# A change to a kernel

A Trainium2 kernel in raw Bass. Each change is traced through the code before it is run; then its result is given, and at the end why.

## The inputs

From the reference program:

~~~python
kernel_name = 'mk_flamingo_gated_d1_seqx_r2_4460f4'
~~~

The reference program's inputs, by name, type and shape:

~~~text
x: float32 [4, 1024, 512]
ctx_1024: float32 [4, 1024, 512]
g_xattn: float32 [1]
g_ffn: float32 [1]
L0_ffn_w_gate: float32 [1536, 512]
L0_ffn_w_up: float32 [1536, 512]
L0_ffn_w_down: float32 [512, 1536]
~~~

## The kernel

This version passes the check below. Parts that the changes do not touch are left out, as marked.

~~~python
from contextlib import ExitStack
import concourse.bass as bass
import numpy as np
from concourse import mybir
ALU = mybir.AluOpType
ACT = mybir.ActivationFunctionType
AX = mybir.AxisListType
F32 = mybir.dt.float32
F16 = mybir.dt.float16
I16 = mybir.dt.int16
U16 = mybir.dt.uint16
B, T, H, NH, HD, I = 4, 1024, 512, 16, 32, 1536
N = B * T
NT = N // 128
OT = I // 128
CC = H // 128
NCH = N // 512
# ... lines 18 to 20 left out
QPOW, KPOW = 2.0 ** -5, 2.0 ** -6
NQ = B * NH // 4
NHALF = 2 * NQ
LEAD = 2
# ... lines 25 to 33 stand in the diff
    for b, steps in enumerate(STAT_STEPS):
        for i, g in enumerate(steps):
            jobs.setdefault(g - 4, []).append(("load", 8 * b + 8 + i))
            jobs.setdefault(g, []).append(("stat", 8 * b + 8 + i))
# ... lines 38 to 40 left out
def gate_weight_jobs():
# ... lines 42 to 44 left out
    for k in range(OT):
# ... lines 46 to 55 left out
    for k in range(OT):
        g, g1, g2 = (8 * k + (8 if k >= first else 0) for first in (3, 2, 1))
# ... lines 58 to 66 left out
def other_weight_jobs():
# ... lines 68 to 70 left out
    for m, u in ((1, 0), (2, 22)):
        for k in range(OT):
# ... lines 73 to 77 left out
        for k in range(OT):
# ... lines 79 to 85 left out
class Step:
    def __init__(self, g):
# ... lines 88 to 111 left out
        if 0 <= p and p + 2 < NQ and w in (0, 2, 6, 8, 10, 14):
            k = (0, 2, 6, 8, 10, 14).index(w)
# ... lines 114 to 128 left out
        last, inside = hf == NHALF - 1, self.inside and hf < NHALF - 1
        self.sum = (hf, s // 2) if last and s % 2 == 1 else (hf, {1: 0, 4: 2, 7: 1}[s]) if inside and s % 3 == 1 else None
# ... lines 131 to 136 left out
        elif last and s in (3, 5, 7):
# ... lines 138 to 155 left out
def all_steps():
# ... lines 157 to 160 left out
    for i, st in enumerate(steps):
# ... lines 162 to 164 left out
    for b, p in enumerate(DEVIATION_GROUPS):
# ... lines 166 to 171 left out
def x_tile(u, lag):
    cp, i = u // OT, u % OT - lag
# ... lines 174 to 185 left out
UNIT = {use: n for n, use in enumerate(UNIT_USES)}
# ... lines 187 to 206 left out
ALL_ORDER = ("w0", "x_row", "w1", "w2", "g_row", "s_row", "h_row", "u_row", "o_row")
BY_TENSOR = ("x_row", "u_row", "o_row")
# ... lines 209 to 214 left out
class Arena:
    def __init__(self, nc):
        self.nc, self.at, self.end = nc, (nc.sbuf_base + 63) // 64 * 64, nc.sbuf_usable_end // 64 * 64
    def __call__(self, name, shape, dt):
        size = int(np.prod(shape[1:])) * {F32: 4, F16: 2, I16: 2, U16: 2}[dt]
        t = self.nc.alloc_sbuf_tensor_at(name, shape, dt, offset=self.at)
        self.at += (size + 63) // 64 * 64
        assert self.at <= self.end, (name, self.at, self.end)
        return t
class Kernel:
    def __init__(self, nc, ctx, x, ctx_in, gx, gf, wg, wu, wd, cos_d, sin_d, id_d, bias_d, out):
# ... lines 226 to 228 left out
        self.xr = x.rearrange("b (i p) c -> b p i c", p=128)
        self.cr = ctx_in.rearrange("b (i p) c -> b p i c", p=128)
        self.x_rows = x.rearrange("b t c -> (b t) c")
        self.out_rows = out.rearrange("b t c -> (b t) c")
# ... lines 233 to 238 stand in the diff
        self.quad = quad = [ctx.enter_context(nc.psum_tensor(f"quad{i}", [128, 1024], F32)) for i in range(4)]
        self.score = [quad[2][:, 0:512], quad[2][:, 512:1024]]
        self.num, self.den = quad[3][:, 0:512], quad[3][:, 512:1024]
        A = Arena(nc)
# ... lines 243 to 247 left out
        self.mv1 = A("mv1", [128, NT, 2], F32)
        self.mv2 = A("mv2", [128, NT, 2], F32)
        self.rs1 = A("rs1", [128, NT], F32)
        self.nm1 = A("nm1", [128, NT], F32)
        self.rs2 = A("rs2", [128, NT], F32)
        self.nwt = [A(f"nwt{i}", [128, 8], F32) for i in range(4)]
        self.ymax = A("ymax", [128, NT], F32)
        self.red = A("red", [128, 12], F32)
        self.spread = A("spread", [128, 32], F32)
        self.column = A("column", [128, 128], F32)
# ... lines 258 to 264 stand in the diff
        self.tops = A("tops", [128, 1], F32)
        self.topq = A("topq", [128, 1], U16)
        start = A.at
        self.cos = A("cos", [128, 8, HD], F32)
# ... lines 269 to 271 left out
        self.reach = A("reach", [128, NT, 2], F32)
# ... lines 273 to 277 left out
        self.bias = nc.alloc_sbuf_tensor_at("bias", [32, T], F32, offset=A.at - 2 * 8192)
# ... lines 279 to 283 left out
        x2s_at = A.at
# ... lines 285 to 296 left out
        x_and_w = A.at
        self.xl = [A(f"xl{i}", [128, H], F32) for i in range(NXL)]
        A.at = x_and_w
# ... lines 300 to 302 left out
        early = A.at
        self.wi = A("wi", [128, 512], I16)
# ... lines 305 to 307 left out
        self.S = [A(f"S{i}", [128, 8, 4, 4, HD], F16) for i in range(2)]
# ... lines 309 to 311 left out
        gq_at = A.end - 2 * OT * N
        self.gq = nc.alloc_sbuf_tensor_at("gq", [128, OT, N], I16, offset=gq_at)
        A.at = early
        self.Wg = [A(f"Wg{i}", [128, CC, I], F16) for i in range(2)]
        self.xf = [A(f"xf{i}", [128, H], F32) for i in range(NXF)]
# ... lines 317 to 322 stand in the diff
        self.Wu = [[A(f"Wu{i}{j}", [128, CC, 128], F16) for j in range(2)] for i in range(2)]
        gt_at = A.at
        self.gt = [A(f"gt{i}", [128, GW], F32) for i in range(NGT)]
        self.sgm = [A(f"sgm{i}", [128, GW], F32) for i in range(NSG)]
        self.sgq = [A(f"sgq{i}", [128, GW], U16) for i in range(NSG)]
        self.ident16 = A("ident16", [128, 128], F16)
        assert A.at <= gq_at
        A.at = gt_at
# ... lines 331 to 348 stand in the diff
        self.d_cg = [sem(f"d_cg{i}") for i in range(4)]
        self.d_xg = [sem(f"d_xg{i}") for i in range(4)]
        self.d_xl = [sem(f"d_xl{i}") for i in range(NXL)]
        self.d_st = [[sem(f"d_st{i}{j}") for j in range(2)] for i in range(2)]
        self.d_crow = [sem(f"d_crow{i}") for i in range(2)]
        self.d_x2s = sem("d_x2s")
        self.d_xl2 = [sem(f"d_xl2{i}") for i in range(2)]
        self.d_acc = [sem(f"d_acc{i}") for i in range(2)]
        self.d_wl = [sem(f"d_wl{i}") for i in range(NWL)]
# ... lines 358 to 368 stand in the diff
        self.pe_score, self.pe_pv, self.pe_den = sem("pe_score"), sem("pe_pv"), sem("pe_den")
        self.pe_tden, self.pe_tnum = sem("pe_tden"), sem("pe_tnum")
        self.pe_prj, self.pe_down, self.pe_all = sem("pe_prj"), sem("pe_down"), sem("pe_all")
        self.a_tg, self.a_bias = sem("a_tg"), sem("a_bias")
# ... lines 373 to 375 left out
        self.a_xhi, self.a_ev, self.a_gq = sem("a_xhi"), sem("a_ev"), sem("a_gq")
        self.a_sig, self.a_top, self.a_uabs = sem("a_sig"), sem("a_top"), sem("a_uabs")
        self.a_pab, self.a_uq, self.a_oh = sem("a_pab"), sem("a_uq"), sem("a_oh")
# ... lines 379 to 384 left out
        self.v_mx, self.v_sgq, self.v_top, self.v_gmax = sem("v_mx"), sem("v_sgq"), sem("v_top"), sem("v_gmax")
        self.v_g2, self.v_q, self.v_pab, self.v_pmax = sem("v_g2"), sem("v_q"), sem("v_pab"), sem("v_pmax")
        self.v_oq, self.v_ol, self.v_out, self.v_all = sem("v_oq"), sem("v_ol"), sem("v_out"), sem("v_all")
# ... lines 388 to 395 left out
    def bank(self, use, half):
        return self.quad[UNIT[use] % 2][:, 512 * half:512 * half + 512]
# ... lines 398 to 411 left out
    def turned_x(self, i):
        return self.quad[i][:, :].rearrange("c (j t) -> c j t", t=128)
    def all_bank(self, name):
        return self.quad[2 if name == "x_row" else 0][:, 0:128]
# ... lines 416 to 431 left out
def columns(p):
    return p // 4, slice(128 * (p % 4), 128 * (p % 4) + 128)
QS = {n: k for k, n in enumerate(
    ("sx", "rx", "fg", "fu", "gv", "sg", "gr", "rg", "f2", "g2v", "s2", "g2r", "r2",
     "uv", "su", "ur", "ru", "fo", "ov", "so", "orr", "ro", "fin"))}
Q_OPS = ("x_row", "x_s", "x_r", "fg", "fu",
         "g_row", "g_v", "g_s", "g_r0", "g_r", "f2", "s_row",
         "h_row", "h_v", "h_s", "h_r0", "h_r",
# ... lines 440 to 461 stand in the diff
    if ch + 1 == NCH or ch == 0 and i > 0:
        return range(0)
    return range(OT, 2 * OT) if ch == 0 else range(OT * (ch + 1) + 3 * i, OT * (ch + 1) + 3 * i + 3)
def sync_program(e, K):
# ... lines 466 to 480 left out
        tile, sem, _ = K.x_row_buffer(n)
        e.dma_start(tile[:, :], K.x_rows[128 * n:128 * n + 128, :]).then_inc(sem, 16)
    def load_stack(p, w, half):
# ... lines 484 to 493 left out
        rows = slice(4 * half, 4 * half + 4)
        dst = (K.QA, K.KA)[w][p % 2][:, rows, :, :].rearrange("c i h t -> c (i h) t")
        e.dma_start_transpose(dst, K.S[w][:, rows, :, :, :].rearrange("t i h n d -> t (i h n d)")).then_inc(K.d_st[w][half], 16)
# ... lines 497 to 514 left out
    def store_weight(m, n):
        for i in range(2):
            src = K.wh[n % 2][i][:, :]
            if m < 2:
                dst = K.wt_d[m][i][128 * n:128 * n + 128, :]
            else:
                dst = K.wt_d[m][i][128 * (n // 3):128 * (n // 3) + 128, 512 * (n % 3):512 * (n % 3) + 512]
# ... lines 522 to 527 left out
            e.dma_start(dst, src).then_inc(K.d_wh[n % 2][i], 16)
    def load_x(n):
        if n >= NXF:
# ... lines 531 to 537 stand in the diff
    e.dma_start(K.cos[:, :, :], K.cos_d).then_inc(K.d_cs, 16)
    e.dma_start(K.sin[:, :, :], K.sin_d).then_inc(K.d_cs, 16)
    for n in range(4):
# ... lines 541 to 555 left out
    for st in STEPS:
# ... lines 557 to 572 left out
        if st.ffn_loads:
# ... lines 574 to 582 left out
            for n in range(NXF):
# ... lines 584 to 591 left out
                load_weight(*job[1:])
            if job[0] == "wstore":
                store_weight(*job[1:])
# ... lines 595 to 601 stand in the diff
            e.wait_ge(K.pe_prj, 36)
            for h in range(2):
                for i in range(2):
                    e.wait_ge(K.d_wh[h][i], 16 * 12)
        if ot >= 2:
            e.wait_ge(K.pe_prj, 48 + 4 * (ot - 2) + 4)
# ... lines 608 to 612 left out
    for cp in range(4):
        for ot in range(OT):
# ... lines 615 to 621 left out
            store_projection((ot, cp), K.gate_d)
# ... lines 623 to 626 left out
    def load_gate(n):
        cp, ot = n % 4, n // 4
        k = 12 * cp + ot
# ... lines 630 to 636 stand in the diff
            for h in range(2):
                for i in range(2):
# ... lines 639 to 644 stand in the diff
        if ot + 1 < OT:
# ... lines 646 to 702 stand in the diff
        e.wait_ge(K.d_out[k], 16 * len(range(k, NT, NXR)))
def tensor_program(e, K):
    ident = K.ident[:, :]
# ... lines 706 to 746 left out
    before = None
    for st in STEPS:
# ... lines 749 to 772 left out
        if st.out is not None:
            hf = st.out
            for half, src, sem, done in ((0, K.denT, K.a_den, K.pe_tden), (1, K.numT, K.a_num, K.pe_tnum)):
# ... lines 776 to 778 left out
                for i in range(4):
                    mm = e.transpose(ps[:, 128 * i:128 * i + 128], src[:, 128 * i:128 * i + 128], ident)
# ... lines 781 to 783 left out
        before = st
    def project(k, W, cp, h):
        z = k % 4
        c0 = 1024 * cp + 512 * h
        if h == 0 and k >= 4:
            e.wait_ge(K.a_ev, k - 3)
        if k < 48 and k % OT == 0:
            for j in range(NXS):
                e.wait_ge(K.d_xt[j], 16 * (c0 // 512) + 16)
# ... lines 793 to 799 stand in the diff
        e.transpose(K.all_bank(name), K.column[:, :], ident).then_inc(K.pe_all, 1)
    def warm(W, count):
        for n in range(count):
            e.matmul(K.quad[3][:, 0:512], W[:, 0, 0:128], W[:, 1, 0:512], start=True, stop=True)
# ... lines 804 to 809 left out
    for i, n in enumerate(BY_PE):
# ... lines 811 to 813 left out
        for j in range(2 * CC):
            mm = e.matmul(K.quad[i][:, 128 * j:128 * j + 128], K.xs[n % NXS][:, 128 * j:128 * j + 128], K.ident16[:, :], start=True, stop=True)
        mm.then_inc(K.pe_turn, 1)
    warm(K.Wg[0], 4)
    gate_tiles = [(cp, ot) for cp in range(4) for ot in range(OT)]
    halves = [(t, h) for h in range(2) for t in gate_tiles[:4]] + [(t, h) for t in gate_tiles[4:] for h in range(2)]
    for (cp, ot), h in halves:
        project(12 * cp + ot, lambda part, c: K.Wg[part][:, c, 128 * ot:128 * ot + 128], cp, h)
    for ot in range(OT):
        e.wait_ge(K.d_Wu[ot % 2], 32 * (ot // 2) + 32)
# ... lines 824 to 830 stand in the diff
    warm(K.Wd[0], 12)
    def down(ch, i, ot):
        n = 4 * ch + i
        k, z = ch % 2, n % 8
        ps = K.quad[z // 2][:, 512 * (z % 2):512 * (z % 2) + 512]
        sl = slice(128 * i, 128 * i + 128)
# ... lines 837 to 844 stand in the diff
    for ot in range(OT):
        for i in range(4):
            down(0, i, ot)
    for ch in range(1, NCH):
        for i in range(4):
            for ot in range(OT):
                down(ch, i, ot)
def scalar_program(e, K):
    def normalize(p, first, last):
        b = p // 4
        for i in range(first, last):
# ... lines 856 to 866 left out
            e.activation(K.xn[:, i, :], K.xg[p % 4][:, i, :], ACT.Identity, scale=K.rs1[:, n:n + 1], bias=K.nm1[:, n:n + 1]).then_inc(K.a_xn, 1)
    def key_bias(p):
# ... lines 869 to 875 left out
        e.activation(K.S[1][:, :, :, 3, 0:4], K.biasT[:, :, :, 4 * g:4 * g + 4].rearrange("t i n h -> t i h n"), ACT.Copy).then_inc(K.a_kb, 1)
    def high_part(p, w, half):
# ... lines 878 to 886 left out
        rows = slice(4 * half, 4 * half + 4)
        src = K.t1[w][:, rows, :].rearrange("t i (h d) -> t (i h) d", d=HD).unsqueeze(2).to_broadcast([128, 16, 2, HD])
        dst = K.S[w][:, rows, :, :, :].rearrange("t i h n d -> t (i h) n d")
        dst = dst[:, :, 0:3:2, :] if w else dst[:, :, 0:2, :]
        e.activation(dst, src, ACT.Copy).then_inc(K.a_hi, 1)
    def copy_part(p, w, half):
# ... lines 893 to 895 left out
        e.activation(K.bank(use, 0), K.t1[w][:, 4 * half:4 * half + 4, :].rearrange("t i c -> t (i c)"), ACT.Copy).then_inc(K.a_cp, 1)
    def exponent(hf, kt, h):
# ... lines 898 to 910 left out
        e.activation(K.Pb[pb][:, h, :], K.score[h % 2], ACT.Exp, scale=SCALE / (QPOW * KPOW)).then_inc(K.a_exp, 1)
    def high_weight(m, n, src):
# ... lines 913 to 915 left out
        e.activation(K.wh[n % 2][0][:, :], src, ACT.Copy).then_inc(K.a_wh, 1)
    e.wait_ge(K.pe_bias, 1)
    e.activation(K.biasT[:, :, 0:2, :], K.score[0][:, 0:256].rearrange("t (i n h) -> t i n h", n=2, h=16), ACT.Copy).then_inc(K.a_bias, 1)
# ... lines 919 to 927 left out
    for st in STEPS:
# ... lines 929 to 931 left out
        if st.num_out is not None:
# ... lines 933 to 938 left out
            e.activation(K.numT[:, :], K.num, ACT.Copy, scale=K.tg[:, 0:1]).then_inc(K.a_num, 1)
        if st.den_out is not None:
# ... lines 941 to 944 left out
            e.activation(K.denT[:, :], K.den, ACT.Copy).then_inc(K.a_den, 1)
# ... lines 946 to 954 left out
        for job in st.side:
            if job[0] == "whigh":
                high_weight(*job[1:], K.wq[job[2] % NWQ][:, :])
            if job[0] == "wround":
# ... lines 959 to 962 left out
                e.activation(K.wi[:, :], K.wl[k % 3][:, :], ACT.Copy).then_inc(K.a_wi, 1)
            if job[0] == "wrounded":
                m, k = job[1:]
                e.wait_ge(K.a_wi, 2 * k + 1)
                e.activation(K.wl[k % 3][:, :], K.wi[:, :], ACT.Copy).then_inc(K.a_wi, 1)
            if job[0] == "wnorm_1":
                e.wait_ge(K.v_all, ALL_NO["w0"])
                e.activation(K.wmx[:, 2:3], K.wmx[:, 1:2], ACT.Copy, scale=1.0 / 256.0).then_inc(K.a_wn, 1)
            if job[0] == "wnorm_3":
                e.wait_ge(K.v_wsc, 4)
                e.activation(K.wsc[:, :], K.wsc[:, :], ACT.Copy, scale=K.wmx[:, 3:4]).then_inc(K.a_wn, 1)
        for p, i in st.norm:
            normalize(p, i, i + 1)
    def high_x(n):
# ... lines 977 to 979 left out
        e.activation(K.xs[n % NXS][:, 0:H], K.xf[n % NXF][:, :], ACT.Copy, bias=-MAGIC).then_inc(K.a_xhi, 1)
    def evict(k):
        e.wait_ge(K.pe_prj, k + 1)
        if k >= NEV:
            e.wait_ge(K.v_mx, mx_no(k - NEV))
            e.wait_ge(K.d_ev[k % NEV], 16 * (k // NEV))
        e.activation(K.ev[k % NEV][:, :], K.quad[k % 4][:, :], ACT.Copy).then_inc(K.a_ev, 1)
    e.activation(K.ident16[:, :], K.ident[:, :], ACT.Copy).then_inc(K.a_id, 1)
    e.wait_ge(K.d_x2s, 16 * NQ)
    for n in range(8):
        if n == 4:
            e.wait_ge(K.pe_turn, 1)
            e.activation(K.x_columns(BY_PE[0]), K.turned_x(0), ACT.Copy).then_inc(K.d_xt[BY_PE[0]], 16)
        high_x(n)
    for cp in range(4):
        for ot in range(OT):
            evict(12 * cp + ot)
# ... lines 997 to 1001 left out
    sg, rg, ru = K.scalar(QS["sg"]), K.scalar(QS["rg"]), K.scalar(QS["ru"])
    def view(n):
        return K.gq[:, n // 4, GW * (n % 4):GW * (n % 4) + GW]
    def sigmoid(n, i):
        if i >= NSG:
# ... lines 1007 to 1020 stand in the diff
                    if n == 1:
                        e.wait_ge(K.v_all, ALL_NO["s_row"])
                        e.activation(K.top[:, :], K.red[:, 11:12], ACT.Copy, scale=rg).then_inc(K.a_top, 1)
# ... lines 1024 to 1062 stand in the diff
        if ch >= 2 and ot == 0:
            e.wait_ge(K.pe_down, 4 * (ch - 2) + 4)
        e.activation(K.oh[ch % 2][:, ot, :], K.oq[n % 2][:, :], ACT.Copy).then_inc(K.a_oh, 1)
    quantize_up(0)
    for n in range(len(TODO)):
        if n + 1 < len(TODO):
            quantize_up(n + 1)
        high_o(n)
def vector_program(e, K):
    def row_stats(m):
        tile, sem, count = K.x_row_buffer(m)
# ... lines 1074 to 1077 left out
    def row_max(hm, u):
# ... lines 1079 to 1086 left out
        e.tensor_reduce(cm[:, col:col + 1], K.quad[UNIT["max", hm, u] % 2][:, :], AX.X, ALU.max).then_inc(K.v_max, 1)
# ... lines 1088 to 1093 left out
    def low_part(p, w, half):
        rows = slice(4 * half, 4 * half + 4)
# ... lines 1096 to 1098 left out
        dst = K.S[w][:, rows, :, :, :].rearrange("t i h n d -> t (i h) n d")
        src = K.t1[w][:, rows, :].rearrange("t i (h d) -> t (i h) d", d=HD)
        if p > 0:
            e.wait_ge(K.a_cp, part_no(p - 1, w, half))
# ... lines 1103 to 1109 stand in the diff
    for i in range(2):
        e.memset(K.cm[i][:, :], 0.0).then_inc(K.v_cm, 1)
    e.memset(K.S[0][:, :, :, 3, :], QPOW * KPOW).then_inc(K.v_aux, 1)
    e.memset(K.S[1][:, :, :, 3, :], -1.0).then_inc(K.v_aux, 1)
# ... lines 1114 to 1118 left out
    def first_rotation(src, t1, rows, base):
        n = rows.stop - rows.start
        v = src[:, rows, :].rearrange("p i (h d) -> p i h d", d=HD)
# ... lines 1122 to 1139 left out
    first_rotation(K.cg[1], K.t1[1], slice(0, 8), 0)
    e.wait_ge(K.a_xn, 4)
    first_rotation(K.xn, K.t1[0], slice(0, 4), 4)
# ... lines 1143 to 1146 left out
    def everywhere(out, column, name):
        if name in BY_TENSOR:
            e.tensor_reduce(K.column[:, :], column.to_broadcast([128, 128]).unsqueeze(2), AX.X, ALU.max).then_inc(K.v_all, 1)
            e.wait_ge(K.pe_all, BY_TENSOR.index(name) + 1)
            e.tensor_reduce(out, K.all_bank(name), AX.X, ALU.max).then_inc(K.v_all, 1)
            return
        n = ALL_NO[name] - 9
        e.tensor_reduce(K.spread[:, :], column.to_broadcast([128, 32]).unsqueeze(2), AX.X, ALU.max).then_inc(K.v_all, 1)
# ... lines 1155 to 1158 left out
        for i in range(4):
            e.tensor_reduce(out[32 * i:32 * i + 32, :], K.turned[:, :], AX.X, ALU.max).then_inc(K.v_all, 1)
    def weight_now(job):
        what, m = job[:2]
        wm = K.wmx
        if what == "wmax":
# ... lines 1165 to 1169 left out
            e.tensor_reduce(K.wsc[:, 16 * k:16 * k + 16], K.wl[z][:, :].rearrange("p (b e) -> p b e", e=32), AX.X, ALU.max,
                            apply_absolute_value=True).then_inc(K.v_wmax, 1)
        elif what == "wscale" and m > 0:
# ... lines 1173 to 1176 left out
            e.tensor_reduce(wm[:, 4 * m:4 * m + 1], K.wsc[:, :], AX.X, ALU.max).then_inc(K.v_wsc, 1)
        elif what == "wscale_r":
            e.wait_ge(K.g_wsc, 2)
            e.tensor_reduce(K.wsc[:, :], K.wpair[:, :, :], AX.X, ALU.max).then_inc(K.v_wsc, 1)
        elif what == "wscale_i":
            e.wait_ge(K.v_wsc, 1)
            e.reciprocal(K.wrc[:, :], K.wsc[:, :]).then_inc(K.v_wsc, 1)
            e.tensor_reduce(wm[:, 0:1], K.wsc[:, :], AX.X, ALU.max).then_inc(K.v_wsc, 1)
# ... lines 1185 to 1197 left out
    def low_weight(m, k, src):
# ... lines 1199 to 1202 left out
        e.tensor_tensor(K.wh[h][1][:, :], src, K.wh[h][0][:, :], ALU.subtract).then_inc(K.v_wl, 1)
# ... lines 1204 to 1211 left out
    def aggregate(b):
# ... lines 1213 to 1215 left out
        e.tensor_reduce(K.ya[b][0], K.rmx[:, :, :], AX.X, ALU.max).then_inc(K.v_mv2, 1)
        e.tensor_reduce(K.ya[b][1], K.rmn[:, :, :], AX.X, ALU.min).then_inc(K.v_mv2, 1)
    def stats_no(p):
        return 12 * p + 12
    for st in STEPS:
# ... lines 1221 to 1250 left out
        if st.ffn_loads:
            for n in range(NXF):
# ... lines 1253 to 1258 left out
        if st.sum is not None and st.hf == NHALF - 1:
            n = st.sum[1]
# ... lines 1261 to 1263 left out
        if st.stats is not None:
            p, qc, part = st.stats
            g, c = p % 4, slice(4 * qc, 4 * qc + 4)
# ... lines 1267 to 1273 left out
            else:
                o, op = (K.rmx, ALU.max) if part == 1 else (K.rmn, ALU.min)
                e.tensor_reduce(o[:, c, g], K.x2s[:, c, :], AX.X, op).then_inc(K.v_st2, 1)
# ... lines 1277 to 1281 left out
    sc = {n: K.scalar(k) for n, k in QS.items()}
    def global_max(src, name):
        k = 2 * ("x_row", "g_row", "h_row", "u_row", "o_row", "s_row").index(name)
        e.tensor_reduce(K.red[:, k:k + 1], src, AX.X, ALU.max).then_inc(K.v_q, 1)
        e.wait_ge(K.v_q, Q_NO[name])
        everywhere(K.red[:, k + 1:k + 2], K.red[:, k:k + 1], name)
        e.wait_ge(K.v_all, ALL_NO[name])
        return K.red[:, k + 1:k + 2]
    def quant_scale(b, f, names, ops):
        v, s, r0, r = (sc[n] for n in names)
# ... lines 1292 to 1298 left out
    c = slice(8 * (B - 1), 8 * B)
# ... lines 1300 to 1304 left out
    e.tensor_reduce(K.mxt[:, 0:NT], K.reach[:, :, :], AX.X, ALU.max).then_inc(K.v_ymax, 1)
    e.wait_ge(K.v_ymax, 1)
    e.wait_ge(K.g_r2, r2_no(B - 1))
    e.tensor_tensor(K.ymax[:, :], K.mxt[:, 0:NT], K.rs2[:, :], ALU.mult).then_inc(K.v_ymax, 1)
    e.wait_ge(K.v_ymax, 2)
    b0 = global_max(K.ymax[:, :], "x_row")
    e.tensor_scalar(sc["sx"], b0, 1.0 / QMAX, 1e-12, ALU.mult, ALU.max).then_inc(K.v_q, 1)
    e.wait_ge(K.v_q, Q_NO["x_s"])
    e.reciprocal(sc["rx"], sc["sx"]).then_inc(K.v_q, 1)
    e.tensor_tensor(sc["fg"], sc["sx"], K.wmx[:, 2:3], ALU.mult).then_inc(K.v_q, 1)
    def quant_x(n):
# ... lines 1316 to 1318 left out
        e.tensor_scalar(K.xf[n % NXF][:, :], K.xf[n % NXF][:, :], sc["rx"], MAGIC, ALU.mult, ALU.add).then_inc(K.v_xq, 1)
    def low_x(n):
# ... lines 1321 to 1324 left out
        e.scalar_tensor_tensor(xs[:, H:2 * H], K.xf[n % NXF][:, :], MAGIC, xs[:, 0:H], ALU.subtract, ALU.subtract).then_inc(K.v_xlo, 1)
    def largest(k, col):
        e.wait_ge(K.a_ev, k + 1)
        e.tensor_reduce(K.mxt[:, col:col + 1], K.ev[k % NEV][:, :], AX.X, ALU.max, apply_absolute_value=True).then_inc(K.v_mx, 1)
    def highest(k, col):
        e.tensor_reduce(K.mxs[:, col:col + 1], K.ev[k % NEV][:, :], AX.X, ALU.max).then_inc(K.v_mx, 1)
# ... lines 1331 to 1338 left out
    for cp in range(4):
        for ot in range(OT):
            u = 12 * cp + ot
            largest(u, 4 * ot + cp)
# ... lines 1343 to 1351 left out
                elif job[0] == "wround":
                    round_weight(*job[1:])
                else:
                    weight_now(job)
# ... lines 1356 to 1362 stand in the diff
    global_max(K.mxs[:, :], "s_row")
    def view(n):
        return K.gq[:, n // 4, GW * (n % 4):GW * (n % 4) + GW]
    def round_sigmoid(n, i):
        e.wait_ge(K.a_sig, i + 1)
        e.tensor_scalar(K.sgq[n % NSG][:, :], K.sgm[n % NSG][:, :], 65536.0, 65535.0, ALU.mult, ALU.min).then_inc(K.v_sgq, 1)
# ... lines 1369 to 1378 stand in the diff
                    round_sigmoid(n, n)
                    e.wait_ge(K.v_sgq, n + 1)
                    e.tensor_tensor_reduce(out=K.sgm[k][:, :], in0=view(n), in1=K.sgq[k][:, :], scale=-1.0, scalar=0.0, op0=ALU.mult,
                                           op1=ALU.max, accum_out=K.mxg[:, n:n + 1]).then_inc(K.v_gmax, 1)
                else:
                    if n == 48:
# ... lines 1385 to 1389 left out
                        e.wait_ge(K.v_gmax, 48)
                        b2 = global_max(K.mxg[:, :], "h_row")
                        e.wait_ge(K.v_q, Q_NO["f2"])
# ... lines 1393 to 1423 stand in the diff
    quant_scale(bo, sc["fo"], ("ov", "so", "orr", "ro"), ("o_v", "o_s", "o_r0"))
    e.tensor_scalar(sc["fin"], sc["so"], K.wmx[:, 10:11], K.tg[:, 1:2], ALU.mult, ALU.mult).then_inc(K.v_q, 1)
    e.wait_ge(K.v_q, Q_NO["fin"])
    def make_oq(n):
        ch, ot = TODO[n]
        e.wait_ge(K.a_uq, n + 1)
# ... lines 1430 to 1436 stand in the diff
        e.tensor_tensor(K.ol[ch % 2][:, ot, :], K.oq[n % 2][:, :], K.oh[ch % 2][:, ot, :], ALU.subtract).then_inc(K.v_ol, 1)
    def make_o(n):
        if n == 0:
            make_oq(0)
        if n + 1 < len(TODO):
            make_oq(n + 1)
        low_o(n)
    for n in range(OT):
        make_o(n)
    for ch in range(NCH):
        for i in range(4):
            m = 4 * ch + i
            for n in operands_beside(ch, i):
                make_o(n)
            z = m % 8
            ps = K.quad[z // 2][:, 512 * (z % 2):512 * (z % 2) + 512]
            xr = K.xr2[m % NXR][:, :]
            e.wait_ge(K.pe_down, m + 1)
            e.wait_ge(K.d_xr[m % NXR], 16 * (m // NXR) + 16)
            e.scalar_tensor_tensor(xr, ps, sc["fin"], xr, ALU.mult, ALU.add).then_inc(K.v_out, 1)
def gpsimd_program(e, K):
    cb = K.cos[:, :, :].unsqueeze(2).to_broadcast([128, 8, 4, HD])
    sb = K.sin[:, :, :].unsqueeze(2).to_broadcast([128, 8, 4, HD])
    def rope(p, w, part):
        src = K.cg[(p + 1) % 4] if w else K.xn
        v = src[:, :, :].rearrange("p i (h d) -> p i h d", d=HD)
# ... lines 1463 to 1511 left out
    def deviation_1(first, last, base):
        c = slice(first, last)
        w = [t[:, 0:last - first] for t in K.nwt]
        if base == 0:
            e.wait_ge(K.g_half, 6)
        if first == 20:
            e.wait_ge(K.g_r2, R2)
        e.wait_ge(K.v_mv1, last)
        deviation(K.nwt, K.mv1[:, c, 1], K.rs1[:, c], K.g_r1, base)
        step_of(K.rs1[:, c], K.rs1[:, c], K.twice[:, 0:last - first], ALU.mult, K.g_r1, base + 8)
        step_of(w[0], K.mv1[:, c, 0], K.rs1[:, c], ALU.mult, K.g_r1, base + 9)
        step_of(K.nm1[:, c], w[0], K.minus[:, 0:last - first], ALU.mult, K.g_r1, base + 10)
    def deviation_2(b):
        c = slice(8 * b, 8 * b + 8)
# ... lines 1526 to 1531 left out
    def weight(job):
# ... lines 1533 to 1544 left out
        elif job[0] == "wscaled":
            m, k = job[1:]
            blk = K.wl[K.w_buffer(m, 12 + k)[0]][:, :].rearrange("p (b e) -> p b e", e=32)
            scale = K.wsc[:, 16 * k:16 * k + 16].unsqueeze(2).to_broadcast([128, 16, 32])
# ... lines 1549 to 1561 left out
            e.tensor_tensor(K.wq[k % NWQ][:, :].rearrange("p (b e) -> p b e", e=32), blk, scale, ALU.mult).then_inc(K.g_wq, 1)
# ... lines 1563 to 1568 left out
    def second_queries():
        rows = slice(4, 8)
# ... lines 1571 to 1584 left out
    for st in STEPS:
# ... lines 1586 to 1605 left out
        if st.sum is not None and st.hf < NHALF - 1:
            hf, n = st.sum
# ... lines 1608 to 1611 left out
    for half in range(2):
        c = slice(8 * (B - 1) + 4 * half, 8 * (B - 1) + 4 * half + 4)
# ... lines 1614 to 1620 left out
        K = Kernel(nc, ctx, x, ctx_in, gx, gf, wg, wu, wd, cos_d, sin_d, id_d, bias_d, out)
# ... lines 1622 to 1638 left out
def constants():
# ... lines 1640 to 1647 left out
    part = lambda a: (a.astype(np.float32).view(np.uint32) & np.uint32(0xFFFFF000)).view(np.float32)
# ... lines 1649 to 1652 left out
def kernel(**inputs):
# ... lines 1654 to 1660 left out
    for name, a in {**given, **constants()}.items():
        arrays[f"in_{name}_dram"] = a
        args.append(nc.dram_tensor(f"in_{name}_dram", a.shape, _mybir.dt.from_np(a.dtype), kind="ExternalInput").ap())
    args.append(nc.dram_tensor("out_0_dram", (B, T, H), _mybir.dt.float32, kind="ExternalOutput").ap())
# ... lines 1665 to 1667 left out
~~~

## The check

Each version is built for the chip and then run in the instruction-level simulator with its race detector on. The run must end, and the outputs must be finite and agree with the reference within bounds. A version can fail by a data race, a semaphore race, a deadlock, NaN or inf, wrong values, a read of memory that it has not written, or a refusal by the build. The simulator fills memory that was never written with NaN and refuses most reads of bytes that still belong to an earlier tile.

## Change 1, to the kernel above

~~~diff
--- before.py
+++ after.py
@@ -25,9 +25,9 @@
 NXL, NWL, NWQ, NP = 7, 4, 2, 6
 NXF, NXS, NEV, GW = 8, 4, 3, 1024
 NGT, NSG = 3, 2
-NUF, NUQ, NXR = 4, 3, 3
-LATE = 8
-NUA, NPA, AHEAD = 6, 12, 6
+NUW, NUD, NUQ, NXR = 4, 5, 3, 3
+LATE = 4
+NUA = 4
 STAT_STEPS = ((2, 3, 10, 11, 18, 19, 26, 27), tuple(range(35, 99, 8)), tuple(range(99, 163, 8)))
 def layer_norm_jobs():
     jobs = {}
@@ -233,6 +233,7 @@
         self.x2_d = nc.dram_tensor("x2_scratch", (N, H), F32).ap()
         self.x2r = self.x2_d.rearrange("(b i p) c -> b p i c", b=B, p=128)
         self.gate_d = nc.dram_tensor("gate_scratch", (OT, N // GW, 128, GW), F32).ap()
+        self.gated_d = nc.dram_tensor("gated_scratch", (OT, N // GW, 128, GW), I16).ap()
         self.up_d = nc.dram_tensor("up_scratch", (OT, N // GW, 128, GW), F32).ap()
         self.wt_d = [[nc.dram_tensor(f"wt{m}{j}_scratch", shape, F16).ap() for j in range(2)]
                      for m, shape in enumerate(((I, H), (I, H), (H, I)))]
@@ -258,7 +259,7 @@
         self.turned = A("turned", [32, 128], F32)
         self.qs = A("qs", [128, 24], F32)
         self.wmx = A("wmx", [128, 12], F32)
-        self.mxt = A("mxt", [128, 48], F32)
+        self.mxt = A("mxt", [128, 49], F32)
         self.mxs = A("mxs", [128, 48], F32)
         self.mxg = A("mxg", [128, 49], F32)
         self.top = A("top", [128, 1], I16)
@@ -317,6 +318,7 @@
         self.xs = [A(f"xs{i}", [128, 2 * H], F16) for i in range(NXS)]
         A.at = start
         self.x_hl = A("x_hl", [128, 2 * CC, N], F16)
+        ev_at = A.at
         self.ev = [A(f"ev{i}", [128, GW], F32) for i in range(NEV)]
         after_x = A.at
         assert after_x <= gq_at <= early
@@ -331,18 +333,23 @@
         self.Wd = [A(f"Wd{i}", [128, OT, H], F16) for i in range(2)]
         assert A.at <= gq_at
         A.at = start
-        self.uf = [A(f"uf{i}", [128, GW], F32) for i in range(NUF)]
-        self.uq = [A(f"uq{i}", [128, GW], I16) for i in range(NUQ)]
         self.oh = [A(f"oh{i}", [128, OT, 512], F16) for i in range(2)]
         self.ol = [A(f"ol{i}", [128, OT, 512], F16) for i in range(2)]
+        self.uq = [A(f"uq{i}", [128, 512], I16) for i in range(NUQ)]
         self.oq = [A(f"oq{i}", [128, 512], I16) for i in range(2)]
         self.xr2 = [A(f"xr2{i}", [128, H], F32) for i in range(NXR)]
+        assert A.at <= ev_at
+        A.at = ev_at
+        self.ud = [A(f"ud{i}", [128, 512], F32) for i in range(NUD)]
+        self.gd = [A(f"gd{i}", [128, 512], I16) for i in range(NUD)]
         assert A.at <= gt_at
+        in_words = nc.alloc_sbuf_tensor_at("x_words", [128, 2 * CC, N // 2], F32, offset=start)
+        in_shorts = nc.alloc_sbuf_tensor_at("x_shorts", [128, 2 * CC, N], I16, offset=start)
+        self.uw = [in_words[:, 4 * (i % 2):4 * (i % 2) + 4, 512 * (i // 2):512 * (i // 2) + 512] for i in range(NUW)]
+        self.uqa = [in_shorts[:, 2 * i:2 * i + 2, 2048:3072] for i in range(NUA)]
+        self.prt = [in_words[:, 4 * i:4 * i + 4, 1536:2048] for i in range(2)]
         A.at = x2s_at
         self.wl.append(A("wl3", [128, 512], F32))
-        self.prt = [self.ol[1][:, 4 * i:4 * i + 4, :].rearrange("p a n -> p (a n)").bitcast(F32) for i in range(2)]
-        self.pab = [t[:, 2 * i:2 * i + 2, :].rearrange("p a n -> p (a n)").bitcast(I16) for t in (self.ol[0], self.oh[1]) for i in range(NPA // 2)]
-        self.uqa = [self.oh[0][:, 2 * i:2 * i + 2, :].rearrange("p a n -> p (a n)").bitcast(I16) for i in range(NUA)]
         def sem(name):
             return ctx.enter_context(nc.semaphore(name))
         self.d_id, self.d_g, self.d_cs, self.d_bias = sem("d_id"), sem("d_g"), sem("d_cs"), sem("d_bias")
@@ -358,11 +365,11 @@
         self.d_wh = [[sem(f"d_wh{i}{j}") for j in range(2)] for i in range(2)]
         self.d_Wg, self.d_Wd = sem("d_Wg"), sem("d_Wd")
         self.d_Wu = [sem(f"d_Wu{i}") for i in range(2)]
-        self.d_xf = [sem(f"d_xf{i}") for i in range(NXF)]
+        self.d_rows = [sem(f"d_rows{i}") for i in range(NXF)]
         self.d_xt = [sem(f"d_xt{i}") for i in range(NXS)]
         self.d_ev = [sem(f"d_ev{i}") for i in range(NEV)]
-        self.d_gt = [sem(f"d_gt{i}") for i in range(NGT)]
-        self.d_uf = [sem(f"d_uf{i}") for i in range(NUF)]
+        self.d_gate = [sem(f"d_gate{i}") for i in range(NGT)]
+        self.d_uw = [sem(f"d_uw{i}") for i in range(NUW)]
         self.d_xr = [sem(f"d_xr{i}") for i in range(NXR)]
         self.d_out = [sem(f"d_out{i}") for i in range(NXR)]
         self.pe_bias, self.pe_max = sem("pe_bias"), sem("pe_max")
@@ -440,22 +447,28 @@
          "u_row", "u_v", "u_s", "u_r0", "u_r",
          "o_row", "fo", "o_v", "o_s", "o_r0", "o_r", "fin")
 Q_NO = {n: k + 1 for k, n in enumerate(Q_OPS)}
+GATED = (45, 46, 47) + tuple(range(45))
 def gate_plan():
     plan, done = [], 0
     for step in range(1, 49):
-        until = 48 * step // 25 if step <= 25 else 48 + (48 - LATE) * min(step - 25, 21) // 21
+        until = 2 * min(step, 46)
         plan.append(range(done, until))
         done = until
     assert done == 96 - LATE
     return plan
 GATE_PLAN = gate_plan()
-PAB_ON_ACT = [n % 4 != 3 for n in range(48)]
+def stored_in(step):
+    return [n - 48 for n in GATE_PLAN[step - 1] if n >= 48] if step > 0 else []
+def signless_in(step):
+    first, last = [max(0, min(2 * (u - 26), 38) + max(0, 2 * (u - 45))) for u in (step - 1, step)]
+    return range(first, last)
+SIGNLESS = signless_in(47).stop
+UNITS = [(45,), (46,), (47,)] + [(2 * j, 2 * j + 1) for j in range(22)] + [(44,)]
+NU = len(UNITS)
 def mx_no(k):
     return 2 * k + 2 if k < 48 else 49 + k
-def pab_no(n):
-    return sum(PAB_ON_ACT[i] == PAB_ON_ACT[n] for i in range(n + 1))
-def g2_tail():
-    return range(48 - LATE, 50 - LATE), {2 * i + 1: 50 - LATE + i for i in range(LATE - 2)}
+def gate_sem_no(n):
+    return 16 * (48 // NGT) + 16 * (n // NGT) + 16
 BY_PE = (2, 3)
 TODO = [(ch, ot) for ch in range(NCH) for ot in range(OT)]
 def operands_beside(ch, i):
@@ -531,7 +544,7 @@
             e.wait_ge(K.v_xlo, n - NXF + 1)
         if n % 8 == 0:
             e.wait_ge(K.d_x2s, 64 * (n // 8) + 64)
-        e.dma_start(K.xf[n % NXF][:, :], K.x2_d[128 * n:128 * n + 128, :]).then_inc(K.d_xf[n % NXF], 16)
+        e.dma_start(K.xf[n % NXF][:, :], K.x2_d[128 * n:128 * n + 128, :]).then_inc(K.d_rows[n % NXF], 16)
     def turn_x(n):
         e.wait_ge(K.v_xlo, n + 1)
         e.dma_start_transpose(K.x_hl[:, :, 128 * n:128 * n + 128], K.xs[n % NXS][:, :]).then_inc(K.d_xt[n % NXS], 16)
@@ -595,7 +608,7 @@
     def store_projection(n, dst_d):
         ot, cp = n
         k = (12 * cp + ot) if dst_d is K.gate_d else 48 + 4 * ot + cp
-        e.wait_ge(K.a_ev, k + 1)
+        e.wait_ge(K.a_ev, k + 1 + (k == 95))
         e.dma_start(dst_d[ot, cp, :, :], K.ev[k % NEV][:, :]).then_inc(K.d_ev[k % NEV], 16)
     def load_wu(ot):
         if ot == 0:
@@ -630,7 +643,7 @@
         e.wait_ge(K.d_ev[k % NEV], 16 * (k // NEV + 1))
         if n >= NGT:
             e.wait_ge(K.a_gq, n - NGT + 1)
-        e.dma_start(K.gt[n % NGT][:, :], K.gate_d[ot, cp, :, :]).then_inc(K.d_gt[n % NGT], 16)
+        e.dma_start(K.gt[n % NGT][:, :], K.gate_d[ot, cp, :, :]).then_inc(K.d_gate[n % NGT], 16)
     def load_wd(part, j):
         if part == j == 0:
             e.wait_ge(K.a_gq, 48)
@@ -639,6 +652,31 @@
                     e.wait_ge(K.d_wh[h][i], 16 * 18)
         rows = slice(128 * j, 128 * j + 128)
         e.dma_start_transpose(K.Wd[part][:, :, rows], K.wt_d[2][part][rows, :]).then_inc(K.d_Wd, 16)
+    def store_gated(n):
+        t = GATED[n]
+        if n >= NGT:
+            e.wait_ge(K.d_gate[n % NGT], gate_sem_no(n - NGT))
+        e.wait_ge(K.v_g2, n + 1)
+        e.dma_start(K.gated_d[t // 4, t % 4, :, :], K.gq[:, t // 4, GW * (t % 4):GW * (t % 4) + GW]).then_inc(K.d_gate[n % NGT], 16)
+    def load_product(j):
+        i = j + 3
+        if j < NUW:
+            e.wait_ge(K.pe_prj, 93 + j // 2)
+        else:
+            e.wait_ge(K.a_uabs, i - NUW + 1)
+        for k, t in enumerate(UNITS[i]):
+            n = 48 + t
+            e.wait_ge(K.d_ev[n % NEV], 16 * (n // NEV + 1))
+            dst = K.uw[j % NUW][:, 2 * k:2 * k + 2, :]
+            e.dma_start(dst, K.up_d[t // 4, t % 4, :, :].rearrange("p (a w) -> p a w", w=512)).then_inc(K.d_uw[j % NUW], 16)
+    def load_o(n):
+        ch, ot = TODO[n]
+        if n >= NUD:
+            e.wait_ge(K.a_uq, n - NUD + 1)
+            e.wait_ge(K.v_oq, n - NUD + 1)
+        c = 512 * (ch % 2)
+        e.dma_start(K.ud[n % NUD][:, :], K.up_d[ot, ch // 2, :, c:c + 512]).then_inc(K.d_rows[n % NUD], 16)
+        e.dma_start(K.gd[n % NUD][:, :], K.gated_d[ot, ch // 2, :, c:c + 512]).then_inc(K.d_rows[n % NUD], 16)
     load_gate(0)
     load_gate(1)
     for ot in range(OT):
@@ -646,57 +684,47 @@
             load_wu(ot + 1)
         for cp in range(4):
             store_projection((ot, cp), K.up_d)
+            if ot == OT - 1 and cp < 2:
+                load_product(2 * cp)
+                load_product(2 * cp + 1)
             for n in GATE_PLAN[4 * ot + cp]:
                 if n + 2 < 48:
                     load_gate(n + 2)
+            for n in stored_in(4 * ot + cp):
+                store_gated(n)
             if cp == 1 and ot >= 8:
                 load_wd(0, ot - 8)
-    uf_uses = [0]
-    def load_up(ot, cp, sl, w):
-        n = uf_uses[0]
-        uf_uses[0] += 1
-        if n >= NUF:
-            if n - NUF < 48:
-                e.wait_ge(K.a_uabs, n - NUF + 1)
-            else:
-                e.wait_ge(K.a_uq, n - NUF - 48 + 1)
-        e.dma_start(K.uf[n % NUF][:, 0:w], K.up_d[ot, cp, :, sl]).then_inc(K.d_uf[n % NUF], 16)
-    def load_product(n):
-        load_up(n // 4, n % 4, slice(0, GW), GW)
-    def load_o(n):
-        ch, ot = TODO[n]
-        load_up(ot, ch // 2, slice(512 * (ch % 2), 512 * (ch % 2) + 512), 512)
     def load_xr(n):
         if n >= NXR:
             e.wait_ge(K.d_out[n % NXR], 16 * (n // NXR))
         e.dma_start(K.xr2[n % NXR][:, :], K.x2_d[128 * n:128 * n + 128, :]).then_inc(K.d_xr[n % NXR], 16)
+    for n in stored_in(47) + stored_in(48):
+        store_gated(n)
+    for j in range(NUW, NU - 3):
+        load_product(j)
+        if j == NUW + 1:
+            for n in range(48 - LATE, 48):
+                store_gated(n)
+        if j in (8, 11, 14, 17):
+            load_wd(1, j // 3 - 2)
     for k in range(NEV):
         e.wait_ge(K.d_ev[k], 16 * 32)
-    e.wait_ge(K.pe_prj, 96)
-    for n in range(NUF - 1):
-        load_product(n)
-    for n in range(48):
-        if n + NUF - 1 < 48:
-            load_product(n + NUF - 1)
-        if n in (24, 29, 34, 39):
-            if n == 24:
-                e.wait_ge(K.v_g2, 48)
-            load_wd(1, n // 5 - 4)
-    for n in range(NUF - 1):
+    for k in range(NGT):
+        e.wait_ge(K.d_gate[k], gate_sem_no(47))
+    for n in range(NUD):
         load_o(n)
+    e.wait_ge(K.v_pmax, NU)
     load_xr(0)
     for n in range(OT):
-        if n == 0:
-            load_o(NUF - 1)
-        load_o(n + NUF)
+        load_o(n + NUD)
     for ch in range(NCH):
         for i in range(4):
             m = 4 * ch + i
             if m + 1 < NT:
                 load_xr(m + 1)
             for n in operands_beside(ch, i):
-                if n + NUF < len(TODO):
-                    load_o(n + NUF)
+                if n + NUD < len(TODO):
+                    load_o(n + NUD)
             e.wait_ge(K.v_out, m + 1)
             e.dma_start(K.out_rows[128 * m:128 * m + 128, :], K.xr2[m % NXR][:, :]).then_inc(K.d_out[m % NXR], 16)
     for k in range(NXR):
@@ -793,7 +821,7 @@
         terms = [(0, c, c) for c in range(CC)] + [(0, c, CC + c) for c in range(CC)] + [(1, c, c) for c in range(CC)]
         for n, (part, c, x) in enumerate(terms):
             mm = e.matmul(K.quad[z][:, 512 * h:512 * h + 512], W(part, c), K.x_hl[:, x, c0:c0 + 512], start=n == 0, stop=n == 11)
-        if h == 1:
+        if h == 1 or k == 95:
             mm.then_inc(K.pe_prj, 1)
     def turn_column(name):
         e.wait_ge(K.v_all, ALL_NO[name] - 1)
@@ -824,7 +852,7 @@
         for cp in range(4):
             for h in range(2):
                 project(48 + 4 * ot + cp, lambda part, c: K.Wu[ot % 2][part][:, c, :], cp, h)
-    e.wait_ge(K.a_ev, 96)
+    e.wait_ge(K.a_ev, 97)
     turn_column("u_row")
     e.wait_ge(K.d_Wd, 128)
     turn_column("o_row")
@@ -837,8 +865,10 @@
         if n >= 8 and ot == 0:
             e.wait_ge(K.v_out, n - 7)
         if i == 0:
-            e.wait_ge(K.v_ol, OT * ch + ot + 1)
+            e.wait_ge(K.a_oh, OT * ch + ot + 1)
         for m, (o, r) in enumerate(((K.oh, 0), (K.ol, 0), (K.oh, 1))):
+            if i == 0 and m == 1:
+                e.wait_ge(K.v_ol, OT * ch + ot + 1)
             mm = e.matmul(ps, o[k][:, ot, sl], K.Wd[r][:, ot, :], start=ot == m == 0, stop=ot == OT - 1 and m == 2)
         if ot == OT - 1:
             mm.then_inc(K.pe_down, 1)
@@ -1007,14 +1037,28 @@
             e.wait_ge(K.v_sgq, i - NSG + 1)
             if i - NSG < 48:
                 e.wait_ge(K.v_gmax, i - NSG + 1)
-        e.activation(K.sgm[n % NSG][:, :], view(n), ACT.Sigmoid, scale=sg).then_inc(K.a_sig, 1)
+        e.activation(K.sgm[i % NSG][:, :], view(n), ACT.Sigmoid, scale=sg).then_inc(K.a_sig, 1)
+    def evict_last():
+        k = 95
+        e.wait_ge(K.v_mx, mx_no(k - NEV))
+        e.wait_ge(K.d_ev[k % NEV], 16 * (k // NEV))
+        e.wait_ge(K.pe_prj, 96)
+        e.activation(K.ev[k % NEV][:, 0:512], K.quad[k % 4][:, 0:512], ACT.Copy).then_inc(K.a_ev, 1)
+        e.wait_ge(K.pe_prj, 97)
+        e.activation(K.ev[k % NEV][:, 512:1024], K.quad[k % 4][:, 512:1024], ACT.Copy).then_inc(K.a_ev, 1)
+    def signless(n):
+        e.wait_ge(K.d_gate[n % NGT], gate_sem_no(n))
+        e.activation(view(GATED[n]), view(GATED[n]), ACT.Abs).then_inc(K.a_pab, 1)
     e.wait_ge(K.v_q, Q_NO["g_r"])
     for ot in range(OT):
         for cp in range(4):
-            evict(48 + 4 * ot + cp)
+            if (ot, cp) == (OT - 1, 3):
+                evict_last()
+            else:
+                evict(48 + 4 * ot + cp)
             for n in GATE_PLAN[4 * ot + cp]:
                 if n < 48:
-                    e.wait_ge(K.d_gt[n % NGT], 16 * (n // NGT) + 16)
+                    e.wait_ge(K.d_gate[n % NGT], 16 * (n // NGT) + 16)
                     e.activation(view(n), K.gt[n % NGT][:, :], ACT.Copy, scale=rg).then_inc(K.a_gq, 1)
                     e.wait_ge(K.a_gq, n + 1)
                     sigmoid(n, n)
@@ -1024,39 +1068,42 @@
                         e.wait_ge(K.a_top, 1)
                         e.activation(K.tops[:, :], K.top[:, :], ACT.Sigmoid, scale=sg).then_inc(K.a_top, 1)
                 else:
-                    sigmoid(n - 48, n)
-    def gate_abs(n):
-        if PAB_ON_ACT[n]:
-            e.wait_ge(K.v_g2, n + 1)
-            if n >= NPA:
-                e.wait_ge(K.v_pmax, n - NPA + 1)
-            e.activation(K.pab[n % NPA], view(n), ACT.Abs).then_inc(K.a_pab, 1)
-    first, beside = g2_tail()
-    for n in first:
-        sigmoid(n, 48 + n)
-    e.wait_ge(K.pe_prj, 96)
-    for n in range(AHEAD):
-        gate_abs(n)
+                    sigmoid(GATED[n - 48], n)
+            for n in signless_in(4 * ot + cp):
+                signless(n)
+    def up_abs(i):
+        width = len(UNITS[i])
+        if i < 3:
+            src = K.ev[(48 + UNITS[i][0]) % NEV][:, :].rearrange("p (a w) -> p a w", w=GW)
+        else:
+            e.wait_ge(K.d_uw[(i - 3) % NUW], 32 * ((i - 3) // NUW) + 16 * width)
+            src = K.uw[(i - 3) % NUW][:, 0:2 * width, :].rearrange("p (b a) w -> p b a w", a=2)
+        if i >= NUA:
+            e.wait_ge(K.v_pmax, i - NUA + 1)
+        dst = K.uqa[i % NUA][:, 0:width, :]
+        if i >= 3:
+            dst = dst.rearrange("p b (a w) -> p b a w", w=512)
+        e.activation(dst, src, ACT.Abs, scale=ru).then_inc(K.a_uabs, 1)
+    late = [(GATED[n], 48 + n) for n in range(48 - LATE, 48)]
+    sigmoid(*late[0])
+    sigmoid(*late[1])
+    e.wait_ge(K.pe_prj, 97)
+    for n in range(SIGNLESS, 48 - LATE):
+        signless(n)
     e.wait_ge(K.v_q, Q_NO["u_r"])
-    uf_uses = 0
-    for n in range(48):
-        e.wait_ge(K.d_uf[uf_uses % NUF], 16 * (uf_uses // NUF) + 16)
-        if n >= NUA:
-            e.wait_ge(K.v_pmax, n - NUA + 1)
-        e.activation(K.uqa[n % NUA], K.uf[uf_uses % NUF][:, :], ACT.Abs, scale=ru).then_inc(K.a_uabs, 1)
-        uf_uses += 1
-        if n in beside:
-            sigmoid(beside[n], 48 + beside[n])
-        if n + AHEAD < 48:
-            gate_abs(n + AHEAD)
+    for i in range(NU):
+        up_abs(i)
+        if i < 2:
+            sigmoid(*late[2 + i])
+        if 5 < i < 6 + LATE:
+            signless(48 - LATE + i - 6)
     def quantize_up(n):
-        u = 48 + n
-        e.wait_ge(K.d_uf[u % NUF], 16 * (u // NUF) + 16)
+        e.wait_ge(K.d_rows[n % NUD], 16 * (NT // NXF) + 32 * (n // NUD) + 32)
         if n >= NUQ:
             e.wait_ge(K.v_oq, n - NUQ + 1)
         else:
-            e.wait_ge(K.v_pmax, 48)
-        e.activation(K.uq[n % NUQ][:, 0:512], K.uf[u % NUF][:, 0:512], ACT.Copy, scale=ru).then_inc(K.a_uq, 1)
+            e.wait_ge(K.v_pmax, NU)
+        e.activation(K.uq[n % NUQ][:, :], K.ud[n % NUD][:, :], ACT.Copy, scale=ru).then_inc(K.a_uq, 1)
     def high_o(n):
         ch, ot = TODO[n]
         e.wait_ge(K.v_oq, n + 1)
@@ -1103,7 +1150,7 @@
             src = K.bank(("part", p, w, half), 0).rearrange("t (g d) -> t g d", d=HD)
         e.scalar_tensor_tensor(dst[:, :, 2 - w, :], src, 1.0, dst[:, :, 0, :], ALU.mult, ALU.subtract).then_inc(K.v_lo, 1)
     def centre_x(n):
-        e.wait_ge(K.d_xf[n % NXF], 16 * (n // NXF) + 16)
+        e.wait_ge(K.d_rows[n % NXF], 16 * (n // NXF) + 16)
         if n % 8 == 0:
             e.wait_ge(K.g_r2, r2_no(n // 8))
         e.tensor_scalar(K.xf[n % NXF][:, :], K.xf[n % NXF][:, :], K.mv2[:, n, 0:1], K.rs2[:, n:n + 1], ALU.subtract, ALU.mult).then_inc(K.v_xc, 1)
@@ -1356,7 +1403,7 @@
     e.wait_ge(K.v_wsc, wsc_no(1, 6))
     e.tensor_tensor(sc["fu"], sc["sx"], K.wmx[:, 6:7], ALU.mult).then_inc(K.v_q, 1)
     e.wait_ge(K.v_mx, mx_no(47))
-    bg = global_max(K.mxt[:, :], "g_row")
+    bg = global_max(K.mxt[:, 0:48], "g_row")
     e.wait_ge(K.v_q, Q_NO["fu"])
     quant_scale(bg, sc["fg"], ("gv", "sg", "gr", "rg"), ("g_v", "g_s", "g_r0"))
     e.tensor_scalar(sc["f2"], sc["sg"], 1.0 / 65536.0, None, ALU.mult).then_inc(K.v_q, 1)
@@ -1369,10 +1416,18 @@
     def gated(n):
         round_sigmoid(n, 48 + n)
         e.wait_ge(K.v_sgq, 48 + n + 1)
-        e.scalar_tensor_tensor(view(n), K.sgq[n % NSG][:, :], sc["r2"], view(n), ALU.mult, ALU.mult).then_inc(K.v_g2, 1)
+        e.scalar_tensor_tensor(view(GATED[n]), K.sgq[n % NSG][:, :], sc["r2"], view(GATED[n]), ALU.mult, ALU.mult).then_inc(K.v_g2, 1)
+    def largest_of_last():
+        ev = K.ev[95 % NEV]
+        for h in range(2):
+            e.wait_ge(K.a_ev, 96 + h)
+            e.tensor_reduce(K.mxt[:, 47 + h:48 + h], ev[:, 512 * h:512 * h + 512], AX.X, ALU.max, apply_absolute_value=True).then_inc(K.v_mx, 1)
     for ot in range(OT):
         for cp in range(4):
-            largest(48 + 4 * ot + cp, 4 * ot + cp)
+            if (ot, cp) == (OT - 1, 3):
+                largest_of_last()
+            else:
+                largest(48 + 4 * ot + cp, 4 * ot + cp)
             for n in GATE_PLAN[4 * ot + cp]:
                 if n < 48:
                     k = n % NSG
@@ -1393,31 +1448,24 @@
                         quant_scale(b2, sc["f2"], ("g2v", "s2", "g2r", "r2"), ("h_v", "h_s", "h_r0"))
                         e.wait_ge(K.v_q, Q_NO["h_r"])
                     gated(n - 48)
-    e.wait_ge(K.v_mx, mx_no(95))
+    e.wait_ge(K.v_mx, mx_no(95) + 1)
     bu = global_max(K.mxt[:, :], "u_row")
     quant_scale(bu, sc["fu"], ("uv", "su", "ur", "ru"), ("u_v", "u_s", "u_r0"))
-    first, beside = g2_tail()
-    for n in first:
+    for n in range(48 - LATE, 48):
         gated(n)
-    for n in range(48):
-        z = n % NPA
-        if n in beside:
-            gated(beside[n])
-        if PAB_ON_ACT[n]:
-            e.wait_ge(K.a_pab, pab_no(n))
-        else:
-            e.wait_ge(K.v_g2, n + 1)
-            if n >= NPA:
-                e.wait_ge(K.v_pmax, n - NPA + 1)
-            e.scalar_tensor_tensor(K.pab[z], view(n), -1.0, view(n), ALU.mult, ALU.max).then_inc(K.v_pab, 1)
-            e.wait_ge(K.v_pab, pab_no(n))
-        e.wait_ge(K.a_uabs, n + 1)
-        if n >= 2:
-            e.wait_ge(K.v_pmax, n - 1)
-        e.tensor_tensor_reduce(out=K.prt[n % 2], in0=K.uqa[n % NUA], in1=K.pab[z], scale=1.0, scalar=0.0, op0=ALU.mult,
-                               op1=ALU.max, accum_out=K.mxt[:, n:n + 1]).then_inc(K.v_pmax, 1)
-    e.wait_ge(K.v_pmax, 48)
-    bo = global_max(K.mxt[:, :], "o_row")
+    for i, unit in enumerate(UNITS):
+        t, width = unit[0], len(unit)
+        e.wait_ge(K.a_uabs, i + 1)
+        e.wait_ge(K.a_pab, GATED.index(unit[-1]) + 1)
+        if i >= 2:
+            e.wait_ge(K.v_pmax, i - 1)
+        u = K.uqa[i % NUA][:, 0:width, :].rearrange("p b (a w) -> p b a w", w=512)
+        g = K.gq[:, t // 4, GW * (t % 4):GW * (t % 4) + GW * width].rearrange("p (b a w) -> p b a w", a=2, w=512)
+        out = K.prt[i % 2][:, 0:2 * width, :].rearrange("p (b a) w -> p b a w", a=2)
+        e.tensor_tensor_reduce(out=out, in0=u, in1=g, scale=1.0, scalar=0.0, op0=ALU.mult, op1=ALU.max,
+                               accum_out=K.mxt[:, i:i + 1]).then_inc(K.v_pmax, 1)
+    e.wait_ge(K.v_pmax, NU)
+    bo = global_max(K.mxt[:, 0:NU], "o_row")
     e.wait_ge(K.v_q, Q_NO["u_s"])
     e.tensor_tensor(sc["fo"], sc["s2"], sc["su"], ALU.mult).then_inc(K.v_q, 1)
     e.wait_ge(K.v_q, Q_NO["fo"])
@@ -1430,7 +1478,7 @@
         if n >= 2:
             e.wait_ge(K.a_oh, n - 1)
             e.wait_ge(K.v_ol, n - 1)
-        e.scalar_tensor_tensor(K.oq[n % 2][:, :], K.uq[n % NUQ][:, 0:512], sc["ro"], K.gq[:, ot, 512 * ch:512 * ch + 512], ALU.mult, ALU.mult).then_inc(K.v_oq, 1)
+        e.scalar_tensor_tensor(K.oq[n % 2][:, :], K.uq[n % NUQ][:, :], sc["ro"], K.gd[n % NUD][:, :], ALU.mult, ALU.mult).then_inc(K.v_oq, 1)
     def low_o(n):
         ch, ot = TODO[n]
         e.wait_ge(K.a_oh, n + 1)
~~~

### Trace

1. Hunks in order.
   - Constants: NUW=4, NUD=5, LATE=4, NUA=4.
   - DRAM `gated_d` is added.
   - `mxt` grows to 49 columns.
   - `ev_at` is named. The `x_hl` region is re-overlaid with `uw`, `uqa`, `prt`, then `oh, ol, uq, oq, xr2`. `ud, gd` lie at `ev_at`.
   - Semaphores: `d_xf`→`d_rows`, `d_gt`→`d_gate`, `d_uf`→`d_uw`.
   - Plans: `GATED`, `GATE_PLAN`, `stored_in`, `signless_in`, `UNITS`.
   - Sync: `store_gated`, `load_product`, `load_o`, reordered tail.
   - PE: `pe_prj` gains an increment at k=95; `down` waits `a_oh`, then `v_ol`.
   - Scalar: `evict_last`, in-place `signless`, `up_abs`.
   - Vector: `GATED` order, `largest_of_last`, unit products, `gd` operand.

2. Plans. `until = 2 * min(step, 46)` ends at 92 = 96-LATE, so the assert holds. Index 24 yields (48,49) and index 45 yields (90,91); 46 and 47 are empty. `stored_in(s)` therefore gives stores 2(s-25), +1 for s=25..46. The extra call `stored_in(47) + stored_in(48)` could repeat the loop's own `stored_in(47)`, but `GATE_PLAN[46]` is empty. `signless_in`: 27→0,1; 45→36,37; 46→38,39; 47→40,41. SIGNLESS=42; then 42,43; then 44..47 at i=6..9. Each index appears once and in order, which `a_pab` counting needs. UNITS has 3+22+1=26 entries.

3. Does `uw` overwrite columns the PE still reads? `uw[0..1]` are words 0..511 of chunks 0-3 and 4-7, fp16 columns 0..1023; `uw[2..3]` are columns 1024..2047. The last readers are k=92 (cp 0) and k=93 (cp 1). `e.wait_ge(K.pe_prj, 93 + j // 2)` gives 93 for j=0,1 and 94 for j=2,3, which is exactly those finished projections. `uqa` (columns 2048..3071) and `prt` (3072..4095) are written after scalar's `e.wait_ge(K.pe_prj, 97)`, the latter through `a_uabs`. No overlap is live.

4. The split k=95. PE increments at h=0 (96) and h=1 (97). z=3: the halves are the two banks of quad[3], so the 96-stage evict reads one bank while PE writes the other. The Trainium skill's PSUM page confines collisions to the same bank and quadrant, so this pair is safe. `a_ev` ends at 97; the store waits `k + 1 + (k == 95)` = 97; PE waits 97. `v_mx`: `mx_no(95)`=144, plus one = 145, equal to 96+47+2. `mxt` columns 47 and 48 are both filled before `K.mxt[:, :]` is read; "g_row" reads only 0:48, so the unwritten column 48 is not touched early.

5. `d_gate` carries loads, then stores. Each of three semaphores gets 16 loads, 256; `gate_sem_no(0)`=272 and `gate_sem_no(47)`=512. Could a store's increment help meet a load's wait? Store 0 waits `v_g2` 1, which follows all 48 `v_gmax`, hence every scalar load wait. Store n≥3 waits for store n-3 on its own semaphore. No wait is ambiguous.

6. In-place Abs. `signless(n)` waits `gate_sem_no(n)`, so the signed copy has left `gq`; that store itself waited `v_g2` n+1. Products wait `a_pab` at `GATED.index(unit[-1]) + 1`: 1 for t=45, 5 for (0,1), 47 for (42,43), 48 for 44. The final `make_oq` reads signed `gd`, not `gq`, so signs survive.

7. Deadlock around stores. Scalar step 27 needs stores 0,1 from sync step 25, which needs vector step 24. Step 47 needs 40,41 from sync step 45, where `load_product(2)` and `(3)` need `pe_prj` 94 and the `d_ev` counts of stores issued well before. In the tail, signless 44 (after `up_abs(6)`) needs the store after `load_product(5)`, which waits `a_uabs` 5, already given. Store 44 needs `v_g2` 45; vector runs gated 44..47 before any product, and the late sigmoids 94,95 come at i=0,1, before the first `v_pmax` wait at i=4. `up_abs(9)` needs j=6, issued after store 47 on `a_uabs` 6. The chain advances.

8. `uw` reuse: j≥4 has i=j+3 and waits `a_uabs` j, that is unit j-1, the previous occupant of slot j%4. Scalar's wait is `32 * ((i - 3) // NUW) + 16 * width`; for i=25 (j=22, slot 2) this is 160+16=176 after five pairs. The DRAM sources are covered by `d_ev`: for n=92, 16*31, and store 95 on that semaphore follows `evict_last`'s wait for the same 496.

9. `ev` is read directly for units 45,46,47: k=93,94,95 in slots 0,1,2, the final occupants. `ud`/`gd` take 10240+5120=15360 bytes over `ev` (12288) and part of `Wu` (4096 more), under `gt_at`. `load_o(0)` follows `load_product(22)`, which waited `a_uabs` 22, and all `d_ev` at 512, so readers of `ev` and `Wu` are finished. The `gated_d` reads follow `d_gate` 512 on all three.

10. `d_rows`: eight semaphores hold 4 loads each, 64. `quantize_up` waits `64 + 32*(n//5) + 32`, the full pair. Reuse waits `a_uq` and `v_oq` n-4, covering both `ud` and `gd`. n=0 waits 96, n=5 waits 128.

11. Final overlay: 24576+24576+3072+2048+6144=60416, under 65536. Writers are `load_xr(0)`, after `v_pmax` NU; `uq`, after NU; `oq`/`oh`/`ol`, after those. All `uw`, `uqa` and `prt` accesses precede `v_pmax` 26. `Wd[1]` covers the 12288 bytes of `sgm` and `sgq`; the removed `v_g2` 48 wait is replaced by `store_gated(47)` at j=5, before the loads at j=8,11,14,17, which give parts 0..3. `d_Wd` still reaches 128.

12. `down` starts on `a_oh` for m=0 (`oh`), and `v_ol` stands before m=1 for i=0; later i follow in PE order. The first write to quad[0] follows the o_row read through `v_oq` and `a_oh`.

13. Operand legality: unit products are [128,w,2,512] in three free dimensions as written; the operands merge to fewer dimensions. Input and output shapes match, and t even keeps t, t+1 in one `gq` row. `mxt` grows from 192 to 256 aligned bytes; the full space total cannot be formed, as allocations are left out.

14. No fault was found. The riskiest new access is the in-place Abs over `gq` while the signed copy is stored; `e.wait_ge(K.d_gate[n % NGT], gate_sem_no(n))` closes it. Remaining doubt is the unseen space total and builder rules for the reshaped reduce. The forecast is a pass.

Verdict before the run: it passes the check (chance of passing: 85 in 100).

### Result

The version passed the check.

## Why change 1 passed

A near version failed with a data race:

~~~text
RaceCondition: Single-core race (core 0)
READ(ev2_163) without proper synchronization with prior op WRITE(ev2_163) which is Activation instruction #1733, but this READ is only synchronized with Activation instructions through #1732. The current op is SDMA packets on HWDGE queue of SP (qSPDynamicHW) engines 0,1,2,3,4,5,6,7,8,9,10,11,12,13,14,15 (#613 on engine 0).
Prior Instruction I-20763 : ACT Activation wait:S[pe_prj]>=97 out=[dt.float32@ev2_163_set+512:[[1024, 128], [1, 512]]] in=[dt.float32@quad3_set+512:[[1024, 128], [1, 512]], 0, 1, 0] func=ActivationFunctionType.Copy  update:S[a_ev]++1
[cut]
~~~

From that version to this one:

~~~diff
--- before.py
+++ after.py
@@ -609,5 +609,5 @@
         ot, cp = n
         k = (12 * cp + ot) if dst_d is K.gate_d else 48 + 4 * ot + cp
-        e.wait_ge(K.a_ev, k + 1)
+        e.wait_ge(K.a_ev, k + 1 + (k == 95))
         e.dma_start(dst_d[ot, cp, :, :], K.ev[k % NEV][:, :]).then_inc(K.d_ev[k % NEV], 16)
     def load_wu(ot):
~~~

The change splits the last projection. `evict_last` writes `ev` for k=95 in two halves, each followed by `.then_inc(K.a_ev, 1)`. The first half takes `a_ev` to 96; the second, `K.ev[k % NEV][:, 512:1024]`, takes it to 97. `store_projection` sends the whole row `K.ev[k % NEV][:, :]` to DRAM, so the place where the old count breaks is its wait. The rule comes from the code: a store of all 1024 columns must wait until the last write to them is complete, here by waiting for that write's increment.

Here `e.wait_ge(K.a_ev, k + 1 + (k == 95))` waits for 97, so both halves have landed. The near version waited `k + 1`, that is 96, met after the first half. Its message shows exactly that: the unordered write is the Activation with `wait:S[pe_prj]>=97` on `ev2_163_set+512`, updating `a_ev`; 95 % 3 = 2 names `ev2`, and the reader is an SDMA transfer on the SP queue, synchronized one instruction short.

Other waits on `a_ev` count to 97 too: PE waits `e.wait_ge(K.a_ev, 97)` before `turn_column("u_row")`, and `largest_of_last` waits `96 + h` per half.

On a chip. No chip run of this version is shown, and a pass in the simulator leaves that open.

The trace in hindsight. The forecast was right. Step 4 decided it: "the store waits `k + 1 + (k == 95)` = 97", the one difference from the near version. Recounted: 26 units, SIGNLESS 42, `d_gate` 272 and 512, the unit-25 wait 176, `d_ev` 496, `ud`/`gd` 15360 bytes, the overlay 60416; these hold. Step 7's `up_abs(9)` chain also holds: j=6 waits `a_uabs` 6. The doubt of steps 13 and 14 about the reshaped reduce and the space total is settled by the pass as far as build and simulator go; the total could not be formed from the printed lines, as step 13 said. Step 11's claim that `Wd[1]` covers `sgm` and `sgq` follows from the printed lines: both layouts start at `gt_at`, and `gt` and `Wd[0]` take 12288 bytes each.

To carry over. When one producing write is split into two that each increment a semaphore, recount every wait on that semaphore: a wait on it that guards a read of the whole buffer must count the second increment, one that guards a read of one half that half's own.
